# Non-zero first thresholds for the loop semaphores, and a separate release semaphore for the output buffer

A Trainium2 kernel in raw Bass, reviewed for correctness before it was run.

## The reference

~~~python
import numpy as np
import jax
import jax.numpy as jnp
def _softmax(x, axis=-1):
    return jax.nn.softmax(x, axis=axis)
def _gelu(x):
    return jax.nn.gelu(x, approximate=True)
def _silu(x):
    return jax.nn.silu(x)
def _sigmoid(x):
    return jax.nn.sigmoid(x)
def _layernorm(x, axis=-1, eps=1e-05):
    m = jnp.mean(x, axis=axis, keepdims=True)
    v = jnp.var(x, axis=axis, keepdims=True)
    return (x - m) / jnp.sqrt(v + eps)
def _scatter_add(tgt, idx, src, axis=0):
    return tgt.at[idx].add(src)
def _segment_sum(src, seg, n):
    return jax.ops.segment_sum(src, seg, n)
kernel_name = 'mk_sandwich_d1_jaxref_r2_320b6b'
def setup_inputs(seed: int=0):
    np.random.seed(seed)
    _w = jnp.asarray
    def _L0_attn_setup():
        import jax, jax.numpy as jnp
        import numpy as np
        D_MODEL = 512
        NUM_HEADS = 16
        HEAD_DIM = D_MODEL // NUM_HEADS
        ALPHA = 1.0
        key = jax.random.key(seed)
        ks = jax.random.split(key, 9)
        B, T, D = (2, 1024, D_MODEL)
        s = 1.0 / np.sqrt(D)
        inp = {'x': jax.random.normal(ks[0], (B, T, D), dtype=jnp.float32), 'Wq': jax.random.uniform(ks[1], (D, D), jnp.float32, -s, s), 'bq': jax.random.uniform(ks[2], (D,), jnp.float32, -s, s), 'Wk': jax.random.uniform(ks[3], (D, D), jnp.float32, -s, s), 'bk': jax.random.uniform(ks[4], (D,), jnp.float32, -s, s), 'Wv': jax.random.uniform(ks[5], (D, D), jnp.float32, -s, s), 'bv': jax.random.uniform(ks[6], (D,), jnp.float32, -s, s), 'Wo': jax.random.uniform(ks[7], (D, D), jnp.float32, -s, s), 'bo': jax.random.uniform(ks[8], (D,), jnp.float32, -s, s)}
        return inp
    _L0_attn_in = _L0_attn_setup()
    def _L0_ffn_setup():
        import jax, jax.numpy as jnp
        import numpy as np
        IN_FEATURES = 512
        ACT_BITS = 4
        def _hadamard(size: int) -> np.ndarray:
            h = np.array([[1.0]], dtype=np.float64)
            while h.shape[0] < size:
                h = np.block([[h, h], [h, -h]])
            return (h / np.sqrt(size)).astype(np.float32)
        def _quantize_activations(x, bits=ACT_BITS):
            pos = 2 ** (bits - 1) - 1
            neg = 2 ** (bits - 1)
            scale = jnp.clip(jnp.max(jnp.abs(jax.lax.stop_gradient(x)), axis=-1, keepdims=True), 1e-05) / pos
            q = jnp.clip(jnp.round(x / scale), -neg, pos) * scale
            return x + jax.lax.stop_gradient(q - x)
        def _ternary_quantize_ste(w):
            scale = jnp.clip(jnp.mean(jnp.abs(jax.lax.stop_gradient(w)), axis=1, keepdims=True), 1e-05)
            n = w / scale
            tern = jnp.where(n > 0.5, 1.0, jnp.where(n < -0.5, -1.0, 0.0))
            q = tern * scale
            return w + jax.lax.stop_gradient(q - w)
        key = jax.random.key(seed)
        k1, k2 = jax.random.split(key)
        x = jax.random.normal(k1, (8, 4096, IN_FEATURES), dtype=jnp.float32)
        bound = 1.0 / np.sqrt(IN_FEATURES)
        weight = jax.random.uniform(k2, (512, IN_FEATURES), dtype=jnp.float32, minval=-bound, maxval=bound)
        return {'x': x, 'weight': weight}
    _L0_ffn_in = _L0_ffn_setup()
    _d = {'L0_attn_x': _L0_attn_in['x'], 'L0_attn_Wq': _L0_attn_in['Wq'], 'L0_attn_bq': _L0_attn_in['bq'], 'L0_attn_Wk': _L0_attn_in['Wk'], 'L0_attn_bk': _L0_attn_in['bk'], 'L0_attn_Wv': _L0_attn_in['Wv'], 'L0_attn_bv': _L0_attn_in['bv'], 'L0_attn_Wo': _L0_attn_in['Wo'], 'L0_attn_bo': _L0_attn_in['bo'], 'L0_ffn_weight': _L0_ffn_in['weight']}
    _x0 = _d['L0_attn_x']
    _d['L0_attn_x'] = jax.random.normal(jax.random.fold_in(jax.random.key(seed), 1), (8, 1024, 512), dtype=_x0.dtype)
    del _x0
    return _d
def reference(L0_attn_x, L0_attn_Wq, L0_attn_bq, L0_attn_Wk, L0_attn_bk, L0_attn_Wv, L0_attn_bv, L0_attn_Wo, L0_attn_bo, L0_ffn_weight):
    def _L0_attn_ref(x, Wq, bq, Wk, bk, Wv, bv, Wo, bo):
        import jax, jax.numpy as jnp
        import numpy as np
        D_MODEL = 512
        NUM_HEADS = 16
        HEAD_DIM = D_MODEL // NUM_HEADS
        ALPHA = 1.0
        B, T, D = x.shape
        H, hd = (NUM_HEADS, HEAD_DIM)
        def split_heads(y):
            return y.reshape(B, T, H, hd).transpose(0, 2, 1, 3)
        Q = split_heads(x @ Wq.T + bq)
        K = split_heads(x @ Wk.T + bk)
        V = split_heads(x @ Wv.T + bv)
        scores = jnp.einsum('bhid,bhjd->bhij', Q, K) / jnp.sqrt(jnp.float32(hd))
        t = jnp.arange(T)
        delta = t[:, None] - t[None, :]
        causal_mask = delta < 0
        decay = jnp.where(causal_mask, 0.0, -delta.astype(jnp.float32) ** ALPHA)
        scores = jnp.where(causal_mask, -jnp.inf, scores) + decay
        attn = jax.nn.softmax(scores, axis=-1)
        out = jnp.einsum('bhij,bhjd->bhid', attn, V)
        out = out.transpose(0, 2, 1, 3).reshape(B, T, D)
        return out @ Wo.T + bo
    def _L0_ffn_ref(x, weight):
        import jax, jax.numpy as jnp
        import numpy as np
        IN_FEATURES = 512
        ACT_BITS = 4
        def _hadamard(size: int) -> np.ndarray:
            h = np.array([[1.0]], dtype=np.float64)
            while h.shape[0] < size:
                h = np.block([[h, h], [h, -h]])
            return (h / np.sqrt(size)).astype(np.float32)
        def _quantize_activations(x, bits=ACT_BITS):
            pos = 2 ** (bits - 1) - 1
            neg = 2 ** (bits - 1)
            scale = jnp.clip(jnp.max(jnp.abs(jax.lax.stop_gradient(x)), axis=-1, keepdims=True), 1e-05) / pos
            q = jnp.clip(jnp.round(x / scale), -neg, pos) * scale
            return x + jax.lax.stop_gradient(q - x)
        def _ternary_quantize_ste(w):
            scale = jnp.clip(jnp.mean(jnp.abs(jax.lax.stop_gradient(w)), axis=1, keepdims=True), 1e-05)
            n = w / scale
            tern = jnp.where(n > 0.5, 1.0, jnp.where(n < -0.5, -1.0, 0.0))
            q = tern * scale
            return w + jax.lax.stop_gradient(q - w)
        H = jnp.asarray(_hadamard(IN_FEATURES))
        xh = x @ H
        xq = _quantize_activations(xh)
        wq = _ternary_quantize_ste(weight)
        return jnp.einsum('bsi,oi->bso', xq, wq)
    x = L0_attn_x
    x = x + _layernorm(_L0_attn_ref(_layernorm(x, axis=-1), L0_attn_Wq, L0_attn_bq, L0_attn_Wk, L0_attn_bk, L0_attn_Wv, L0_attn_bv, L0_attn_Wo, L0_attn_bo), axis=-1)
    x = x + _layernorm(_L0_ffn_ref(_layernorm(x, axis=-1), L0_ffn_weight), axis=-1)
    return x
_drawn_inputs = setup_inputs
def setup_inputs(seed=0):
    import zlib
    import numpy as np
    out = dict(_drawn_inputs(seed))
    spreads = {}
    factors = {}
    for name, (base, spread) in spreads.items():
        noise = np.random.default_rng([zlib.crc32(name.encode()), seed]).standard_normal(out[name].shape)
        drawn = base * np.exp(spread * noise) if base else spread * noise
        out[name] = jnp.asarray(drawn.astype(out[name].dtype))
    for name, factor in factors.items():
        out[name] = (out[name] * factor).astype(out[name].dtype)
    return out
~~~

## The kernel before

This version passed the check below.

~~~python
from contextlib import ExitStack
import concourse.bass as bass
from concourse import mybir
P = 128
B, T, D = 8, 1024, 512
NH, HD = 16, 32
TT = T // P
KC = D // P
HALF = T // 2
EPS = 1e-5
QMAX = 7.0
ROUND = 1.5 * 2.0 ** 23
SCALE = float(HD) ** -0.5
HAD = float(D) ** -0.5
LOW = -3.0e38
ALU = mybir.AluOpType
ACT = mybir.ActivationFunctionType
F32 = mybir.dt.float32
BF16 = mybir.dt.bfloat16
AX_X = mybir.AxisListType.X
def halves(lo, hi):
    return [(a, b) for a, b in ((lo, min(hi, HALF)), (max(lo, HALF), hi)) if a < b]
def general_path(nc, x, wqT, wkT, wvT, woT, bq, bk, bv, bo, wff, hadamard, identity, decay, maskT, rank3, out):
    with ExitStack() as ctx:
        def sb(name, shape, dt):
            return ctx.enter_context(nc.sbuf_tensor("g_" + name, shape, dt))
        def sem(name):
            return ctx.enter_context(nc.semaphore("g_" + name))
        bank = ctx.enter_context(nc.psum_tensor("g_bank", [P, 2 * T], F32))
        headout = ctx.enter_context(nc.psum_tensor("g_headout", [P, T], F32))
        sums = ctx.enter_context(nc.psum_tensor("g_sums", [P, T], F32))
        w_sb = {n: sb("w" + n, [P, KC, D], F32) for n in "qkvo"}
        had = sb("had", [P, KC, D], F32)
        ident = sb("ident", [P, P], F32)
        identb = sb("identb", [P, P], BF16)
        ones = sb("ones", [P, P], F32)
        decay_sb = sb("decay", [P, T], F32)
        maskT_sb = sb("maskT", [P, P], F32)
        key_rows = sb("key_rows", [P, T], F32)
        query_rows = sb("query_rows", [P, T], F32)
        bqk = sb("bqk", [P, 2, KC], F32)
        bqs = sb("bqs", [P, KC], F32)
        bv_bc = sb("bv_bc", [P, D], F32)
        bo_bc = sb("bo_bc", [P, D], F32)
        ffscale_bc = sb("ffscale_bc", [P, D], F32)
        tern = sb("tern", [P, KC, D], BF16)
        ternT = sb("ternT", [P, KC, D], BF16)
        ffcol = sb("ffcol", [P, 4, KC], F32)
        X = sb("X", [P, TT, D], F32)
        Y = sb("Y", [P, TT, D], F32)
        xT = sb("xT", [P, KC, T], F32)
        QT = sb("QT", [P, KC, T], F32)
        KT = sb("KT", [P, KC, T], F32)
        V = sb("V", [P, TT, D], F32)
        OT = sb("OT", [P, KC, T], F32)
        PT = sb("PT", [P, 2, T], F32)
        recip = sb("recip", [P, T], F32)
        norm = sb("norm", [P, 2, D], F32)
        q16 = V[:, 0:TT // 2, :].bitcast(BF16).rearrange("p a n -> p (a n)").rearrange("p (t n) -> p t n", n=D)
        qT = OT[:, 0:KC // 2, :].bitcast(BF16).rearrange("p a n -> p (a n)").rearrange("p (c n) -> p c n", n=T)
        bnst = sb("bnst", [P, TT, 6], F32)
        mv = sb("mv", [P, TT, 2], F32)
        veps = sb("veps", [P, TT], F32)
        rstd = sb("rstd", [P, TT], F32)
        minus_half = sb("minus_half", [P, TT], F32)
        rowmax = sb("rowmax", [P, 2, TT], F32)
        amax = sb("amax", [P, TT], F32)
        qscale = sb("qscale", [P, TT], F32)
        qinv = sb("qinv", [P, TT], F32)
        qscale2 = sb("qscale2", [P, TT], F32)
        consts_in = sem("consts_in")
        ffw_in = sem("ffw_in")
        pool_consts = sem("pool_consts")
        identb_made = sem("identb_made")
        ff_sums = sem("ff_sums")
        ff_step = sem("ff_step")
        tern_turned = sem("tern_turned")
        tern_kept = sem("tern_kept")
        ffscale_spread = sem("ffscale_spread")
        ffscale_kept = sem("ffscale_kept")
        bqs_made = sem("bqs_made")
        x_in = sem("x_in")
        out_done = sem("out_done")
        final = sem("final")
        stats = sem("stats")
        veps_done = sem("veps_done")
        rstd_done = sem("rstd_done")
        normed = sem("normed")
        filled = sem("filled")
        act_kept = sem("act_kept")
        dve_kept = sem("dve_kept")
        scored = sem("scored")
        max_found = sem("max_found")
        max_turned = sem("max_turned")
        max_row = sem("max_row")
        keyed = sem("keyed")
        expd = sem("expd")
        pv_done = sem("pv_done")
        recip_done = sem("recip_done")
        head_done = sem("head_done")
        dve_step = sem("dve_step")
        dve_waited = sem("dve_waited")
        jobs = ([("turn1", "act")] * TT + [("qk", "act")] * (2 * KC * 2) + [("v", "dve")] * TT
                + [("y", "dve")] * TT + [("turn2", "act")] * TT + [("h", "dve")] * TT
                + [("turnq", "act")] * TT + [("f", "dve")] * TT)
        JOBS = len(jobs)
        KEPT = {e: sum(1 for _, k in jobs if k == e) for e in ("act", "dve")}
        kept_sem = {"act": act_kept, "dve": dve_kept}
        first = {}
        for n, (name, _) in enumerate(jobs):
            first.setdefault(name, n)
        def kept_by(n):
            e = jobs[n][1]
            return e, sum(1 for _, k in jobs[:n + 1] if k == e)
        def slot(n):
            return bank[:, (n % 4) * D:(n % 4 + 1) * D]
        block = ctx.enter_context(nc.Block())
        @block.sync
        def _(sp):
            n = 0
            for name, src in (("q", wqT), ("k", wkT), ("v", wvT), ("o", woT)):
                sp.dma_start(w_sb[name][:], src.rearrange("(c p) n -> p c n", p=P)).then_inc(consts_in, 16)
            sp.dma_start(had[:], hadamard.rearrange("(c p) n -> p c n", p=P)).then_inc(consts_in, 16)
            sp.dma_start(ident[:], identity).then_inc(consts_in, 16)
            sp.dma_start(decay_sb[:], decay).then_inc(consts_in, 16)
            sp.dma_start(maskT_sb[:], maskT).then_inc(consts_in, 16)
            sp.dma_start(key_rows[:], rank3[0]).then_inc(consts_in, 16)
            sp.dma_start(query_rows[:], rank3[1]).then_inc(consts_in, 16)
            with nc.allow_non_contiguous_dma(reason="two bias columns of 2 KiB"):
                sp.dma_start(bqk[:, 0, :], bq.rearrange("(c p) -> p c", p=P)).then_inc(consts_in, 16)
                sp.dma_start(bqk[:, 1, :], bk.rearrange("(c p) -> p c", p=P)).then_inc(consts_in, 16)
            sp.dma_start(bv_bc[:], bv.partition_broadcast(P)).then_inc(consts_in, 16)
            sp.dma_start(bo_bc[:], bo.partition_broadcast(P)).then_inc(consts_in, 16)
            sp.dma_start(Y[:, 0:KC, :], wff.rearrange("(c p) n -> p c n", p=P)).then_inc(ffw_in, 16)
            with sp.Fori(0, B) as b:
                sp.wait_ge(final, b * TT)
                sp.dma_start(X[:], x[bass.ds(b, 1)].rearrange("a (t p) n -> p (a t) n", p=P)).then_inc(x_in, 16)
                for t in range(TT):
                    sp.wait_ge(final, b * TT + (t + 1))
                    sp.dma_start(out[bass.ds(b, 1), t * P:(t + 1) * P, :].rearrange("a p n -> p (a n)"),
                                 Y[:, t, :]).then_inc(out_done, 16)
            sp.wait_ge(out_done, 16 * TT * B)
        CONSTS = 16 * 14
        @block.gpsimd
        def _(pool):
            nc.gpsimd.memset(ones[:], 1.0).then_inc(pool_consts, 1)
            nc.gpsimd.memset(minus_half[:], -0.5).then_inc(pool_consts, 1)
            pool.wait_ge(pool_consts, 2)
            with pool.Fori(0, B) as b:
                for n in range(1, 5):
                    pool.wait_ge(veps_done, b * 4 + n)
                    nc.gpsimd.tensor_tensor(rstd[:], veps[:], minus_half[:], ALU.pow).then_inc(rstd_done, 1)
        @block.scalar
        def _(act):
            act.wait_ge(consts_in, CONSTS)
            act.wait_ge(ffw_in, 16)
            nc.scalar.activation(bqs[:], bqk[:, 0, :], ACT.Copy, scale=SCALE).then_inc(bqs_made, 1)
            nc.scalar.activation(identb[:], ident[:], ACT.Copy).then_inc(identb_made, 1)
            for c in range(KC):
                if c >= 2:
                    act.wait_ge(ff_sums, c - 1)
                nc.scalar.activation(PT[:, c % 2, 0:D], Y[:, c, :], ACT.Abs,
                                     accum_out=ffcol[:, 0, c:c + 1]).then_inc(ff_sums, 1)
            for c in range(KC):
                act.wait_ge(tern_turned, c + 1)
                nc.scalar.activation(ternT[:, c, :], bank[:, c * D:c * D + D // 2].bitcast(BF16),
                                     ACT.Copy).then_inc(tern_kept, 1)
            act.wait_ge(ffscale_spread, 1)
            nc.scalar.activation(ffscale_bc[:], headout[:, 0:D], ACT.Copy).then_inc(ffscale_kept, 1)
            act.wait_ge(bqs_made, 1)
            with act.Fori(0, B) as b:
                def keep(n, dst, src, func=ACT.Copy, **kw):
                    act.wait_ge(filled, b * JOBS + (n + 1))
                    nc.scalar.activation(dst, src, func, **kw).then_inc(act_kept, 1)
                for t in range(TT):
                    n = first["turn1"] + t
                    keep(n, xT[:, :, t * P:(t + 1) * P], slot(n).rearrange("p (c n) -> p c n", c=KC))
                for m in range(2):
                    for c in range(KC):
                        for half in range(2):
                            n = first["qk"] + (m * KC + c) * 2 + half
                            keep(n, (QT, KT)[m][:, c, half * HALF:(half + 1) * HALF], slot(n), ACT.Identity,
                                 bias=(bqs[:, c:c + 1] if m == 0 else bqk[:, 1, c:c + 1]),
                                 scale=(SCALE if m == 0 else 1.0))
                for h in range(NH):
                    act.wait_ge(max_turned, b * NH + (h + 1))
                    r = h % 4
                    nc.scalar.activation(query_rows[r * HD:r * HD + 1, :], sums[0:1, :], ACT.Copy,
                                         scale=-1.0).then_inc(max_row, 1)
                    for J in range(TT):
                        n = h * TT + J
                        act.wait_ge(keyed, b * NH * TT + (n + 1))
                        if h or J >= 2:
                            act.wait_ge(pv_done, b * NH * TT + (n - 1))
                        else:
                            act.wait_ge(pv_done, b * NH * TT)
                        nc.scalar.activation(PT[:, J % 2, J * P:T], bank[:, (J % 2) * T + J * P:(J % 2 + 1) * T],
                                             ACT.Exp).then_inc(expd, 1)
                for t in range(TT):
                    n = first["turn2"] + t
                    keep(n, xT[:, :, t * P:(t + 1) * P], slot(n).rearrange("p (c n) -> p c n", c=KC))
                for t in range(TT):
                    n = first["turnq"] + t
                    keep(n, qT[:, :, t * P:(t + 1) * P],
                         slot(n)[:, 0:D // 2].bitcast(BF16).rearrange("p (c n) -> p c n", c=KC))
        @block.vector
        def _(dve):
            nstep = [0]
            def link(ins):
                nstep[0] += 1
                ins.then_inc(ff_step, 1)
                dve.wait_ge(ff_step, nstep[0])
            dve.wait_ge(consts_in, CONSTS)
            dve.wait_ge(ffw_in, 16)
            dve.wait_ge(ff_sums, KC)
            link(nc.vector.tensor_scalar(ffcol[:, 1, :], ffcol[:, 0, :], 1.0 / D, 1e-5, ALU.mult, ALU.max))
            link(nc.vector.tensor_scalar(ffcol[:, 2, :], ffcol[:, 1, :], 0.5, None, ALU.mult))
            link(nc.vector.tensor_scalar(ffcol[:, 3, :], ffcol[:, 1, :], -0.5, None, ALU.mult))
            for c in range(KC):
                link(nc.vector.tensor_scalar(V[:, c, :], Y[:, c, :], ffcol[:, 3, c:c + 1], None, ALU.is_lt))
                link(nc.vector.scalar_tensor_tensor(tern[:, c, :], Y[:, c, :], ffcol[:, 2, c:c + 1], V[:, c, :],
                                                    ALU.is_gt, ALU.subtract))
            for c in range(KC):
                link(nc.vector.tensor_scalar(V[:, KC, c * P:(c + 1) * P], ident[:], ffcol[:, 1, c:c + 1],
                                             None, ALU.mult))
            with dve.Fori(0, B) as b:
                STEPS = 4 * (2 * TT) + 2 * TT + 6 * TT + 3 + TT
                step = [0]
                def note(ins):
                    step[0] += 1
                    ins.then_inc(dve_step, 1)
                def settled():
                    dve.wait_ge(dve_step, b * STEPS + step[0])
                def take_wait():
                    dve.sem_inc(dve_waited, 1)
                def statistics(src):
                    for t in range(TT):
                        note(nc.vector.bn_stats(bnst[:, t, :], src[:, t, :]))
                    settled()
                    take_wait()
                    for t in range(TT):
                        note(nc.vector.bn_aggr(mv[:, t, :], bnst[:, t, :]))
                    settled()
                def rstd_of(n):
                    nc.vector.tensor_scalar(veps[:], mv[:, :, 1], EPS, None, ALU.add).then_inc(veps_done, 1)
                    dve.wait_ge(rstd_done, b * 4 + n)
                def turn_in(stage, base):
                    for t in range(TT):
                        if t >= 2:
                            dve.wait_ge(filled, b * JOBS + (first[stage] + t - 1))
                        nc.vector.tensor_scalar(norm[:, t % 2, :], X[:, t, :], mv[:, t, 0:1], rstd[:, t:t + 1],
                                                ALU.subtract, ALU.mult).then_inc(normed, 1)
                dve.wait_ge(x_in, b * 16 + 16)
                statistics(X)
                rstd_of(1)
                turn_in("turn1", 0)
                for t in range(TT):
                    n = first["v"] + t
                    dve.wait_ge(filled, b * JOBS + (n + 1))
                    nc.vector.tensor_tensor(V[:, t, :], slot(n), bv_bc[:], ALU.add).then_inc(dve_kept, 1)
                for h in range(NH):
                    g, r = divmod(h, 4)
                    rows = slice(r * HD, (r + 1) * HD)
                    for I in range(TT):
                        n = h * TT + I
                        W = (I + 1) * P
                        s = bank[:, (I % 2) * T:(I % 2) * T + W]
                        dve.wait_ge(scored, b * NH * TT + (n + 1))
                        if h >= 2:
                            dve.wait_ge(max_turned, b * NH + (h - 1))
                        dst = Y[:, 2 * (I % 4):2 * (I % 4) + 2, :].rearrange("p a n -> p (a n)")[:, 0:W]
                        if h == 0 and I < 4:
                            dve.wait_ge(out_done, b * 16 * TT)
                        else:
                            dve.wait_ge(max_found, b * NH * TT + (max(n - 3, 0)))
                        take_wait()
                        nc.vector.tensor_tensor_reduce(out=dst, in0=s, in1=decay_sb[:, T - W:T], scale=1.0,
                                                       scalar=LOW, op0=ALU.add, op1=ALU.max,
                                                       accum_out=rowmax[:, h % 2, I:I + 1]).then_inc(max_found, 1)
                    dve.wait_ge(pv_done, b * NH * TT + (h + 1) * TT)
                    nc.vector.reciprocal(recip[rows, :], sums[rows, :]).then_inc(recip_done, 1)
                    dve.wait_ge(recip_done, b * NH + (h + 1))
                    nc.vector.tensor_tensor(OT[rows, g, :], headout[rows, :], recip[rows, :],
                                            ALU.mult).then_inc(head_done, 1)
                dve.wait_ge(max_found, b * NH * TT + NH * TT)
                for t in range(TT):
                    n = first["y"] + t
                    dve.wait_ge(filled, b * JOBS + (n + 1))
                    nc.vector.tensor_tensor(Y[:, t, :], slot(n), bo_bc[:], ALU.add).then_inc(dve_kept, 1)
                dve.wait_ge(dve_kept, b * KEPT["dve"] + kept_by(first["y"] + TT - 1)[1])
                statistics(Y)
                rstd_of(2)
                for t in range(TT):
                    note(nc.vector.tensor_scalar(Y[:, t, :], Y[:, t, :], mv[:, t, 0:1], rstd[:, t:t + 1],
                                                 ALU.subtract, ALU.mult))
                settled()
                for t in range(TT):
                    note(nc.vector.tensor_tensor(X[:, t, :], X[:, t, :], Y[:, t, :], ALU.add))
                settled()
                statistics(X)
                rstd_of(3)
                turn_in("turn2", 0)
                for t in range(TT):
                    n = first["h"] + t
                    dve.wait_ge(filled, b * JOBS + (n + 1))
                    col = slice(t, t + 1)
                    note(nc.vector.tensor_reduce(amax[:, col], slot(n), AX_X, ALU.max,
                                                 apply_absolute_value=True))
                    settled()
                    note(nc.vector.tensor_scalar(amax[:, col], amax[:, col], HAD, 1e-5, ALU.mult, ALU.max))
                    settled()
                    note(nc.vector.tensor_scalar(qscale[:, col], amax[:, col], 1.0 / QMAX, None, ALU.mult))
                    settled()
                    note(nc.vector.reciprocal(qinv[:, col], qscale[:, col]))
                    settled()
                    note(nc.vector.tensor_scalar(qinv[:, col], qinv[:, col], HAD, None, ALU.mult))
                    settled()
                    note(nc.vector.tensor_scalar(norm[:, t % 2, :], slot(n), qinv[:, col], ROUND,
                                                 ALU.mult, ALU.add))
                    settled()
                    nc.vector.tensor_scalar(q16[:, t, :], norm[:, t % 2, :], ROUND, QMAX,
                                            ALU.subtract, ALU.min).then_inc(dve_kept, 1)
                note(nc.vector.tensor_tensor(qscale2[:], qscale[:], qscale[:], ALU.mult))
                dve.wait_ge(dve_kept, b * KEPT["dve"] + kept_by(first["h"] + TT - 1)[1])
                for t in range(TT):
                    n = first["f"] + t
                    dve.wait_ge(filled, b * JOBS + (n + 1))
                    nc.vector.tensor_tensor(Y[:, t, :], slot(n), ffscale_bc[:], ALU.mult).then_inc(dve_kept, 1)
                dve.wait_ge(dve_kept, b * KEPT["dve"] + KEPT["dve"])
                statistics(Y)
                note(nc.vector.tensor_tensor(mv[:, :, 1], mv[:, :, 1], qscale2[:], ALU.mult))
                settled()
                rstd_of(4)
                note(nc.vector.tensor_tensor(qinv[:], rstd[:], qscale[:], ALU.mult))
                settled()
                for t in range(TT):
                    note(nc.vector.tensor_scalar(Y[:, t, :], Y[:, t, :], mv[:, t, 0:1], qinv[:, t:t + 1],
                                                 ALU.subtract, ALU.mult))
                settled()
                for t in range(TT):
                    nc.vector.tensor_tensor(Y[:, t, :], Y[:, t, :], X[:, t, :], ALU.add).then_inc(final, 1)
                dve.wait_ge(final, b * TT + TT)
                assert step[0] == STEPS, (step[0], STEPS)
        @block.tensor
        def _(pe):
            pe.wait_ge(pool_consts, 1)
            pe.wait_ge(consts_in, CONSTS)
            pe.wait_ge(identb_made, 1)
            for k in range(KC):
                for c in range(KC):
                    pe.wait_ge(ff_step, 3 + 2 * (c + 1))
                    mm = pe.transpose(bank[:, k * D:k * D + D // 2].bitcast(BF16)[:, c * P:(c + 1) * P],
                                      tern[:, c, k * P:(k + 1) * P], identb[:])
                mm.then_inc(tern_turned, 1)
            pe.wait_ge(ff_step, 3 + 3 * KC)
            for c in range(KC):
                mm = pe.matmul(headout[:, c * P:(c + 1) * P], ones[:], V[:, KC, c * P:(c + 1) * P],
                               start=True, stop=True)
            mm.then_inc(ffscale_spread, 1)
            pe.wait_ge(tern_kept, KC)
            pe.wait_ge(ffscale_kept, 1)
            with pe.Fori(0, B) as b:
                def claim(n):
                    if n >= 4:
                        e, k = kept_by(n - 4)
                        pe.wait_ge(kept_sem[e], b * KEPT[e] + k)
                    else:
                        e = jobs[JOBS - 4 + n][1]
                        pe.wait_ge(kept_sem[e], b * KEPT[e])
                def product(n, lhs, rhs):
                    claim(n)
                    for k in range(KC):
                        mm = pe.matmul(slot(n), lhs(k), rhs(k), start=(k == 0), stop=(k == KC - 1))
                    mm.then_inc(filled, 1)
                def turn(stage, done, per, src, depth, idn, view):
                    for t in range(TT):
                        n = first[stage] + t
                        claim(n)
                        pe.wait_ge(done, b * per[0] + per[1] + (t + 1))
                        for k in range(KC):
                            mm = pe.transpose(view(slot(n))[:, k * P:(k + 1) * P],
                                              src[:, t % depth, k * P:(k + 1) * P], idn[:])
                        mm.then_inc(filled, 1)
                whole = lambda s: s
                turn("turn1", normed, (2 * TT, 0), norm, 2, ident, whole)
                pe.wait_ge(act_kept, b * KEPT["act"] + TT)
                for m in range(2):
                    for c in range(KC):
                        for half in range(2):
                            product(first["qk"] + (m * KC + c) * 2 + half,
                                    lambda k: w_sb["qk"[m]][:, k, c * P:(c + 1) * P],
                                    lambda k: xT[:, k, half * HALF:(half + 1) * HALF])
                for t in range(TT):
                    product(first["v"] + t, lambda k: xT[:, k, t * P:(t + 1) * P],
                            lambda k: w_sb["v"][:, k, :])
                pe.wait_ge(act_kept, b * KEPT["act"] + kept_by(first["v"] - 1)[1])
                pe.wait_ge(dve_kept, b * KEPT["dve"] + kept_by(first["v"] + TT - 1)[1])
                for h in range(NH):
                    g, r = divmod(h, 4)
                    rows = slice(r * HD, (r + 1) * HD)
                    for I in range(TT):
                        n = h * TT + I
                        if I >= 2:
                            pe.wait_ge(max_found, b * NH * TT + (n - 1))
                        elif h:
                            pe.wait_ge(expd, b * NH * TT + (h * TT - 1 + I))
                        for lo, hi in halves(0, (I + 1) * P):
                            mm = pe.matmul(bank[:, (I % 2) * T + lo:(I % 2) * T + hi],
                                           QT[rows, g, I * P:(I + 1) * P], KT[rows, g, lo:hi],
                                           start=True, stop=True)
                        mm.then_inc(scored, 1)
                    pe.wait_ge(max_found, b * NH * TT + (h + 1) * TT)
                    if h:
                        pe.wait_ge(head_done, b * NH + h)
                    for I in range(TT):
                        mm = pe.transpose(sums[0:1, I * P:(I + 1) * P], rowmax[:, h % 2, I:I + 1], ident[:])
                    mm.then_inc(max_turned, 1)
                    pe.wait_ge(max_row, b * NH + (h + 1))
                    def weigh(J):
                        n = h * TT + J
                        pe.wait_ge(expd, b * NH * TT + (n + 1))
                        for lo, hi in halves(J * P, T):
                            pe.matmul(headout[rows, lo:hi], V[:, J, h * HD:(h + 1) * HD], PT[:, J % 2, lo:hi],
                                      start=(J == 0), stop=(J == TT - 1), skip_group_check=True)
                            mm = pe.matmul(sums[rows, lo:hi], ones[:, 0:HD], PT[:, J % 2, lo:hi],
                                           start=(J == 0), stop=(J == TT - 1), skip_group_check=True)
                        mm.then_inc(pv_done, 1)
                    for J in range(TT):
                        n = h * TT + J
                        if J >= 2:
                            pe.wait_ge(expd, b * NH * TT + (n - 1))
                        for lo, hi in halves(J * P, T):
                            dst = bank[:, (J % 2) * T + lo:(J % 2) * T + hi]
                            pe.matmul(dst, KT[rows, g, J * P:(J + 1) * P], QT[rows, g, lo:hi],
                                      start=True, stop=False)
                            mm = pe.matmul(dst, key_rows[r * HD:r * HD + 3, J * P:(J + 1) * P],
                                           query_rows[r * HD:r * HD + 3, lo:hi],
                                           start=False, stop=lo != J * P)
                            if lo == J * P:
                                mm = pe.matmul(dst[:, 0:P], ident[:], maskT_sb[:], start=False, stop=True)
                        mm.then_inc(keyed, 1)
                        if J >= 1:
                            weigh(J - 1)
                    weigh(TT - 1)
                pe.wait_ge(head_done, b * NH + NH)
                pe.wait_ge(expd, b * NH * TT + NH * TT)
                for t in range(TT):
                    product(first["y"] + t, lambda k: OT[:, k, t * P:(t + 1) * P],
                            lambda k: w_sb["o"][:, k, :])
                turn("turn2", normed, (2 * TT, TT), norm, 2, ident, whole)
                pe.wait_ge(act_kept, b * KEPT["act"] + kept_by(first["turn2"] + TT - 1)[1])
                for t in range(TT):
                    product(first["h"] + t, lambda k: xT[:, k, t * P:(t + 1) * P],
                            lambda k: had[:, k, :])
                before = kept_by(first["h"] - 1 - TT)[1]
                turn("turnq", dve_kept, (KEPT["dve"], before), q16, TT, identb,
                     lambda s: s[:, 0:D // 2].bitcast(BF16))
                pe.wait_ge(act_kept, b * KEPT["act"] + KEPT["act"])
                for t in range(TT):
                    product(first["f"] + t, lambda k: qT[:, k, t * P:(t + 1) * P],
                            lambda k: ternT[:, k, :])
def kernel(L0_attn_x, L0_attn_Wq, L0_attn_bq, L0_attn_Wk, L0_attn_bk, L0_attn_Wv, L0_attn_bv, L0_attn_Wo,
           L0_attn_bo, L0_ffn_weight):
    import numpy as np
    import concourse.bacc as bacc
    from concourse.bass_utils import run_bass_kernel_spmd as run
    def turned(w):
        return np.ascontiguousarray(np.asarray(w).T)
    sylvester = np.ones((1, 1), np.float32)
    while sylvester.shape[0] < D:
        sylvester = np.block([[sylvester, sylvester], [sylvester, -sylvester]])
    il, col = np.arange(P)[:, None], np.arange(T)[None, :] - (T - P)
    decay = np.where(col <= il, col - il, LOW).astype(np.float32)
    maskT = np.where(il <= np.arange(P)[None, :], 0.0, LOW).astype(np.float32)
    j = np.arange(T, dtype=np.float32)
    rank3 = np.zeros((2, 4, HD, T), np.float32)
    rank3[0, :, 0:3] = np.stack([np.ones_like(j), j, np.ones_like(j)])
    rank3[1, :, 1:3] = np.stack([np.ones_like(j), -j])
    rank3 = rank3.reshape(2, P, T)
    arrays = {
        "x": np.ascontiguousarray(L0_attn_x),
        "wqT": turned(L0_attn_Wq), "wkT": turned(L0_attn_Wk), "wvT": turned(L0_attn_Wv),
        "woT": turned(L0_attn_Wo),
        "bq": np.asarray(L0_attn_bq), "bk": np.asarray(L0_attn_bk), "bv": np.asarray(L0_attn_bv),
        "bo": np.asarray(L0_attn_bo),
        "wff": np.ascontiguousarray(L0_ffn_weight),
        "hadamard": sylvester, "identity": np.eye(P, dtype=np.float32), "decay": decay, "maskT": maskT, "rank3": rank3,
    }
    nc = bacc.Bacc("TRN2", target_bir_lowering=False, num_devices=1)
    args = [nc.dram_tensor(n, a.shape, mybir.dt.from_np(a.dtype), kind="ExternalInput").ap()
            for n, a in arrays.items()]
    out = nc.dram_tensor("out", (B, T, D), F32, kind="ExternalOutput").ap()
    general_path(nc, *args, out)
    r = run(nc, [arrays], core_ids=[0])
    return r.results[0]["out"]
~~~

## The change

Several waits inside the eight-trip batch loops had a threshold that is zero on the first trip. The change gives `act_kept`, `dve_kept`, `final` and `pv_done` a start value of `PRIME`, posted by the engine that owns each one just before its loop, and raises every wait on them by the same amount. The DMA semaphore `out_done` keeps its multiples of 16. The sync engine waits on it and passes the result to the vector engine through a new primed semaphore, `out_free`.

~~~diff
--- before.py
+++ after.py
@@ -12,8 +12,9 @@
 ROUND = 1.5 * 2.0 ** 23
 SCALE = float(HD) ** -0.5
 HAD = float(D) ** -0.5
 LOW = -3.0e38
+PRIME = 1
 ALU = mybir.AluOpType
 ACT = mybir.ActivationFunctionType
 F32 = mybir.dt.float32
 BF16 = mybir.dt.bfloat16
@@ -80,8 +81,9 @@
         ffscale_kept = sem("ffscale_kept")
         bqs_made = sem("bqs_made")
         x_in = sem("x_in")
         out_done = sem("out_done")
+        out_free = sem("out_free")
         final = sem("final")
         stats = sem("stats")
         veps_done = sem("veps_done")
         rstd_done = sem("rstd_done")
@@ -131,15 +133,18 @@
                 sp.dma_start(bqk[:, 1, :], bk.rearrange("(c p) -> p c", p=P)).then_inc(consts_in, 16)
             sp.dma_start(bv_bc[:], bv.partition_broadcast(P)).then_inc(consts_in, 16)
             sp.dma_start(bo_bc[:], bo.partition_broadcast(P)).then_inc(consts_in, 16)
             sp.dma_start(Y[:, 0:KC, :], wff.rearrange("(c p) n -> p c n", p=P)).then_inc(ffw_in, 16)
+            sp.sem_inc(out_free, PRIME)
             with sp.Fori(0, B) as b:
-                sp.wait_ge(final, b * TT)
+                sp.wait_ge(final, b * TT + PRIME)
                 sp.dma_start(X[:], x[bass.ds(b, 1)].rearrange("a (t p) n -> p (a t) n", p=P)).then_inc(x_in, 16)
                 for t in range(TT):
-                    sp.wait_ge(final, b * TT + (t + 1))
+                    sp.wait_ge(final, b * TT + (t + 1 + PRIME))
                     sp.dma_start(out[bass.ds(b, 1), t * P:(t + 1) * P, :].rearrange("a p n -> p (a n)"),
                                  Y[:, t, :]).then_inc(out_done, 16)
+                sp.wait_ge(out_done, (b + 1) * (16 * TT))
+                sp.sem_inc(out_free, 1)
             sp.wait_ge(out_done, 16 * TT * B)
         CONSTS = 16 * 14
         @block.gpsimd
         def _(pool):
@@ -167,8 +172,9 @@
                                      ACT.Copy).then_inc(tern_kept, 1)
             act.wait_ge(ffscale_spread, 1)
             nc.scalar.activation(ffscale_bc[:], headout[:, 0:D], ACT.Copy).then_inc(ffscale_kept, 1)
             act.wait_ge(bqs_made, 1)
+            act.sem_inc(act_kept, PRIME)
             with act.Fori(0, B) as b:
                 def keep(n, dst, src, func=ACT.Copy, **kw):
                     act.wait_ge(filled, b * JOBS + (n + 1))
                     nc.scalar.activation(dst, src, func, **kw).then_inc(act_kept, 1)
@@ -190,11 +196,11 @@
                     for J in range(TT):
                         n = h * TT + J
                         act.wait_ge(keyed, b * NH * TT + (n + 1))
                         if h or J >= 2:
-                            act.wait_ge(pv_done, b * NH * TT + (n - 1))
+                            act.wait_ge(pv_done, b * NH * TT + (n - 1 + PRIME))
                         else:
-                            act.wait_ge(pv_done, b * NH * TT)
+                            act.wait_ge(pv_done, b * NH * TT + PRIME)
                         nc.scalar.activation(PT[:, J % 2, J * P:T], bank[:, (J % 2) * T + J * P:(J % 2 + 1) * T],
                                              ACT.Exp).then_inc(expd, 1)
                 for t in range(TT):
                     n = first["turn2"] + t
@@ -222,8 +228,10 @@
                                                     ALU.is_gt, ALU.subtract))
             for c in range(KC):
                 link(nc.vector.tensor_scalar(V[:, KC, c * P:(c + 1) * P], ident[:], ffcol[:, 1, c:c + 1],
                                              None, ALU.mult))
+            dve.sem_inc(dve_kept, PRIME)
+            dve.sem_inc(final, PRIME)
             with dve.Fori(0, B) as b:
                 STEPS = 4 * (2 * TT) + 2 * TT + 6 * TT + 3 + TT
                 step = [0]
                 def note(ins):
@@ -269,16 +277,16 @@
                         if h >= 2:
                             dve.wait_ge(max_turned, b * NH + (h - 1))
                         dst = Y[:, 2 * (I % 4):2 * (I % 4) + 2, :].rearrange("p a n -> p (a n)")[:, 0:W]
                         if h == 0 and I < 4:
-                            dve.wait_ge(out_done, b * 16 * TT)
+                            dve.wait_ge(out_free, b + PRIME)
                         else:
                             dve.wait_ge(max_found, b * NH * TT + (max(n - 3, 0)))
                         take_wait()
                         nc.vector.tensor_tensor_reduce(out=dst, in0=s, in1=decay_sb[:, T - W:T], scale=1.0,
                                                        scalar=LOW, op0=ALU.add, op1=ALU.max,
                                                        accum_out=rowmax[:, h % 2, I:I + 1]).then_inc(max_found, 1)
-                    dve.wait_ge(pv_done, b * NH * TT + (h + 1) * TT)
+                    dve.wait_ge(pv_done, b * NH * TT + ((h + 1) * TT + PRIME))
                     nc.vector.reciprocal(recip[rows, :], sums[rows, :]).then_inc(recip_done, 1)
                     dve.wait_ge(recip_done, b * NH + (h + 1))
                     nc.vector.tensor_tensor(OT[rows, g, :], headout[rows, :], recip[rows, :],
                                             ALU.mult).then_inc(head_done, 1)
@@ -286,9 +294,9 @@
                 for t in range(TT):
                     n = first["y"] + t
                     dve.wait_ge(filled, b * JOBS + (n + 1))
                     nc.vector.tensor_tensor(Y[:, t, :], slot(n), bo_bc[:], ALU.add).then_inc(dve_kept, 1)
-                dve.wait_ge(dve_kept, b * KEPT["dve"] + kept_by(first["y"] + TT - 1)[1])
+                dve.wait_ge(dve_kept, b * KEPT["dve"] + kept_by(first["y"] + TT - 1)[1] + PRIME)
                 statistics(Y)
                 rstd_of(2)
                 for t in range(TT):
                     note(nc.vector.tensor_scalar(Y[:, t, :], Y[:, t, :], mv[:, t, 0:1], rstd[:, t:t + 1],
@@ -320,14 +328,14 @@
                     settled()
                     nc.vector.tensor_scalar(q16[:, t, :], norm[:, t % 2, :], ROUND, QMAX,
                                             ALU.subtract, ALU.min).then_inc(dve_kept, 1)
                 note(nc.vector.tensor_tensor(qscale2[:], qscale[:], qscale[:], ALU.mult))
-                dve.wait_ge(dve_kept, b * KEPT["dve"] + kept_by(first["h"] + TT - 1)[1])
+                dve.wait_ge(dve_kept, b * KEPT["dve"] + kept_by(first["h"] + TT - 1)[1] + PRIME)
                 for t in range(TT):
                     n = first["f"] + t
                     dve.wait_ge(filled, b * JOBS + (n + 1))
                     nc.vector.tensor_tensor(Y[:, t, :], slot(n), ffscale_bc[:], ALU.mult).then_inc(dve_kept, 1)
-                dve.wait_ge(dve_kept, b * KEPT["dve"] + KEPT["dve"])
+                dve.wait_ge(dve_kept, b * KEPT["dve"] + KEPT["dve"] + PRIME)
                 statistics(Y)
                 note(nc.vector.tensor_tensor(mv[:, :, 1], mv[:, :, 1], qscale2[:], ALU.mult))
                 settled()
                 rstd_of(4)
@@ -338,9 +346,9 @@
                                                  ALU.subtract, ALU.mult))
                 settled()
                 for t in range(TT):
                     nc.vector.tensor_tensor(Y[:, t, :], Y[:, t, :], X[:, t, :], ALU.add).then_inc(final, 1)
-                dve.wait_ge(final, b * TT + TT)
+                dve.wait_ge(final, b * TT + (TT + PRIME))
                 assert step[0] == STEPS, (step[0], STEPS)
         @block.tensor
         def _(pe):
             pe.wait_ge(pool_consts, 1)
@@ -358,16 +366,17 @@
                                start=True, stop=True)
             mm.then_inc(ffscale_spread, 1)
             pe.wait_ge(tern_kept, KC)
             pe.wait_ge(ffscale_kept, 1)
+            pe.sem_inc(pv_done, PRIME)
             with pe.Fori(0, B) as b:
                 def claim(n):
                     if n >= 4:
                         e, k = kept_by(n - 4)
-                        pe.wait_ge(kept_sem[e], b * KEPT[e] + k)
+                        pe.wait_ge(kept_sem[e], b * KEPT[e] + k + PRIME)
                     else:
                         e = jobs[JOBS - 4 + n][1]
-                        pe.wait_ge(kept_sem[e], b * KEPT[e])
+                        pe.wait_ge(kept_sem[e], b * KEPT[e] + PRIME)
                 def product(n, lhs, rhs):
                     claim(n)
                     for k in range(KC):
                         mm = pe.matmul(slot(n), lhs(k), rhs(k), start=(k == 0), stop=(k == KC - 1))
@@ -382,9 +391,9 @@
                                               src[:, t % depth, k * P:(k + 1) * P], idn[:])
                         mm.then_inc(filled, 1)
                 whole = lambda s: s
                 turn("turn1", normed, (2 * TT, 0), norm, 2, ident, whole)
-                pe.wait_ge(act_kept, b * KEPT["act"] + TT)
+                pe.wait_ge(act_kept, b * KEPT["act"] + TT + PRIME)
                 for m in range(2):
                     for c in range(KC):
                         for half in range(2):
                             product(first["qk"] + (m * KC + c) * 2 + half,
@@ -392,10 +401,10 @@
                                     lambda k: xT[:, k, half * HALF:(half + 1) * HALF])
                 for t in range(TT):
                     product(first["v"] + t, lambda k: xT[:, k, t * P:(t + 1) * P],
                             lambda k: w_sb["v"][:, k, :])
-                pe.wait_ge(act_kept, b * KEPT["act"] + kept_by(first["v"] - 1)[1])
-                pe.wait_ge(dve_kept, b * KEPT["dve"] + kept_by(first["v"] + TT - 1)[1])
+                pe.wait_ge(act_kept, b * KEPT["act"] + kept_by(first["v"] - 1)[1] + PRIME)
+                pe.wait_ge(dve_kept, b * KEPT["dve"] + kept_by(first["v"] + TT - 1)[1] + PRIME)
                 for h in range(NH):
                     g, r = divmod(h, 4)
                     rows = slice(r * HD, (r + 1) * HD)
                     for I in range(TT):
@@ -447,16 +456,16 @@
                 for t in range(TT):
                     product(first["y"] + t, lambda k: OT[:, k, t * P:(t + 1) * P],
                             lambda k: w_sb["o"][:, k, :])
                 turn("turn2", normed, (2 * TT, TT), norm, 2, ident, whole)
-                pe.wait_ge(act_kept, b * KEPT["act"] + kept_by(first["turn2"] + TT - 1)[1])
+                pe.wait_ge(act_kept, b * KEPT["act"] + kept_by(first["turn2"] + TT - 1)[1] + PRIME)
                 for t in range(TT):
                     product(first["h"] + t, lambda k: xT[:, k, t * P:(t + 1) * P],
                             lambda k: had[:, k, :])
-                before = kept_by(first["h"] - 1 - TT)[1]
+                before = kept_by(first["h"] - 1 - TT)[1] + PRIME
                 turn("turnq", dve_kept, (KEPT["dve"], before), q16, TT, identb,
                      lambda s: s[:, 0:D // 2].bitcast(BF16))
-                pe.wait_ge(act_kept, b * KEPT["act"] + KEPT["act"])
+                pe.wait_ge(act_kept, b * KEPT["act"] + KEPT["act"] + PRIME)
                 for t in range(TT):
                     product(first["f"] + t, lambda k: qT[:, k, t * P:(t + 1) * P],
                             lambda k: ternT[:, k, :])
 def kernel(L0_attn_x, L0_attn_Wq, L0_attn_bq, L0_attn_Wk, L0_attn_bk, L0_attn_Wv, L0_attn_bv, L0_attn_Wo,
~~~

## The check

The check is the build for the chip, then a run in the instruction-level simulator with its race detector on. The run must end, and the outputs must be finite and agree with the reference within bounds. The ways it can end:

A. it passes
B. a data race: two accesses to the same memory (SBUF, PSUM or DRAM) that nothing orders, a PSUM bank conflict among them
C. a semaphore race: a wait that different increments can meet, or an increment or clear that is not ordered with a wait and can change what the wait sees
D. deadlock or hang: instructions wait on each other for ever, whether the build finds the cycle, the simulator stops, or the run times out
E. NaN or inf turns up in an output or on the way
F. wrong values: finite, but they differ from the reference by more than the check allows
G. a read of memory that was never written or still holds another tile's data, or an access out of bounds
H. the build refuses the kernel: no space, an operand or instruction that the hardware rules do not allow, or a check of the builder such as low-precision accumulation
I. the chip stops the program with an error

## The review, before the run

**Shifted counts (highest risk).** A wait left unshifted would pass one event early, and a wait shifted on an unprimed semaphore might never be met. Each primed semaphore was followed through all its waits.

- `final`: the prime, then 8 per trip. Sync waits for `b * TT + PRIME` and `b * TT + (t + 1 + PRIME)`, vector for `b * TT + (TT + PRIME)`. All three are shifted.
- `act_kept`: 40 per trip (8 turn1, 16 qk, 8 turn2, 8 turnq), ending at 321. `claim` is shifted in both branches. The four direct waits on the tensor engine (after turn1, before the heads, after turn2, before f) are shifted too.
- `dve_kept`: 32 per trip, ending at 257. Vector's three waits and the tensor engine's wait before the heads are shifted. The `turnq` path is indirect: `before = kept_by(first["h"] - 1 - TT)[1] + PRIME` is 16 + 1, so `turn` waits for 32b + 17 + (t + 1). That is exactly the count once the h job for tile t is kept.
- `pv_done`: 128 per trip. Scalar needs n − 1 earlier weighings and waits for `n - 1 + PRIME`. The h = 0, J < 2 branch waits for 128b + 1. Vector waits for `(h + 1) * TT + PRIME`.
- `normed`, `filled`, `expd`, `max_found`, `keyed` and `head_done` are not primed and their waits are unchanged.

**Y reuse across trips.** The output DMAs read `Y`, and the next trip's `tensor_tensor_reduce` overwrites it. The order is now DMA, then `sp.wait_ge(out_done, (b + 1) * (16 * TT))`, then `sp.sem_inc(out_free, 1)`, then `dve.wait_ge(out_free, b + PRIME)`. At trip b vector needs b + 1, which is the prime plus b finished trips. The `out_done` target is the full total of all DMAs issued so far, so partial completions of several DMAs cannot meet it early. The ninth `out_free` increment is not awaited by anyone and releases nothing.

**X reuse.** The load into `X` still follows all 8 final adds of the previous trip. It now also follows the output drain, which costs overlap but not correctness.

**Do the primes release something early?** The Trainium skill's PSUM page says a sequencer-only increment does not show that earlier engine work has completed. None of the five primes is used that way. Vector's two come after `link` waits. The tensor engine's comes after `tern_kept` and `ffscale_kept`. Scalar's comes after `bqs_made`, and no wait takes `act_kept` = 1 as proof of data. The first `act_kept` wait is 2, which needs turn1's first copy. The in-loop `out_free` increment has its DMA wait in front of it.

**Semaphore races.** Each primed semaphore has one incrementing engine, and its prime precedes that engine's loop in program order. A threshold of 1 on `dve_kept` can only be met by the prime, because the first kept job needs a `filled` from the tensor engine. The same holds for `pv_done` through `expd`.

**Deadlock.** The tensor engine's first `claim` needs vector's prime, which needs only `consts_in`, `ffw_in`, `ff_step` and `ff_sums`. Scalar's first exp needs the tensor engine's prime, which needs `tern_kept` and `ffscale_kept`, both posted before scalar's loop. Sync's first load needs vector's `final` prime. Sync's new wait needs only DMAs it has already issued. No cycle exists.

**Build.** `sem_inc` was already used inside vector's loop. Expressions with two additions (`b * per[0] + per[1] + (t + 1)`) and chained products already built. `(b + 1) * (16 * TT)` and `b + PRIME` are the new shapes. One more semaphore stays under the 256 on the core, of which some are reserved. The largest threshold, `dve_step` at 1112, is unchanged.

**Unchanged.** PSUM slots, matmul start flags, tile shapes, dtypes and arithmetic are untouched, so bank conflicts, NaN and wrong values could come only from a miscounted wait, and none was found.

**Least trusted place:** the `out_free` relay, where DMA completion reaches vector through a sequencer increment. A close second is mixing sequencer and engine increments on one semaphore.

Chances: A 89%, B 2%, C 4%, D 2%, E 0.3%, F 0.5%, G 0.2%, H 1.7%, I 0.3%.

Forecast: A.

## The result

The version passed the check.

## Which parts matter

Each of these was run through the same check:

- the change without its part at lines 362 to 386 (from `with pe.Fori(0, B) as b:`) of the kernel before: failed with a data race ("PsumBankConflict: PSUM bank conflict (core 0): PE WRITE(g_bank) and the earlier Activation READ(g_bank) both use PSUM bank 0, partitions 0-31, and nothing orders them: the earlier instruction is Activation instruction #12 and engine PE is only synchronized with Activation instructions through #11. Two engines may not access one 2048-byte PSUM bank within the same 32-partition quadrant at the same time, reads included and whether or not their bytes overlap (here partitions 0-127 on Activation and 0-127 on PE): the bank is one single-ported RAM per partiti")
- the change without its part at lines 396 to 458 (from `pe.wait_ge(act_kept, b * KEPT["act"] + kept_by(first["v"] - 1)[1])`) of the kernel before: passed the check

## Why

The change holds because each start value and the waits that read it move by the same amount. A wait left unshifted on a primed semaphore would pass one event early. A shifted wait without its prime would come up one short.

**`claim` on the tensor engine decides.** Before a numbered job fills its PSUM slot, it waits for the read of the job four earlier, the last job to use that slot; the score matmuls of the heads use the same banks under other waits. On trip 0, `claim(4)` waits for `b * KEPT[e] + k + PRIME` = 0 + 1 + 1 = 2 on `act_kept`. That count needs the first turn1 copy.

Without the part at lines 362 to 386 the threshold is 1, and `act.sem_inc(act_kept, PRIME)` alone meets it. The tensor engine may then write slot 0 while the scalar engine still reads it.

That run failed with a `PsumBankConflict` on bank 0, with PE synchronized "with Activation instructions through #11". The scalar engine has eleven activations before its loop: one `bqs`, one `identb`, four Abs, four `ternT` and one `ffscale_bc`. If the number counts activations alone, from 1, #12 is the turn1 copy of slot 0 on the first trip, which fits the message.

The same part holds the wait after turn1, `b * KEPT["act"] + TT + PRIME`. One lower, it would leave the copy of tile 7 into `xT` open. Job 9 reads columns 512 to 1023, and `claim(9)` covers only tiles through 5. This wait was not run alone.

**The five waits at lines 396 to 458 have cover elsewhere.** Left unshifted they are each one event short, yet that run passed. Counting the jobs as turn1 0–7, qk 8–23, v 24–31, y 32–39, turn2 40–47, h 48–55, turnq 56–63 and f 64–71, the cover is as follows:

- `act_kept` before the heads: `claim(27)` already waited for job 23, the last qk copy.
- `act_kept` after turn2: `claim(51)` waits for job 47 before h tile 7 reads that block of `xT`.
- `before` in `turnq`: `claim(56)` to `claim(59)` wait for the h jobs of tiles 4 to 7, ahead of the tile each one turns.
- `act_kept` before f: `claim(67)` waits for job 63 before f tile 7 reads that block of `qT`.
- `dve_kept` before the heads: only v job 31 in slot 3 is left open. In head 0 the scores first write slot 3 at I = 5. They wait there for `max_found` 4, which vector posts after that add. `V[:, 7, :]` is read later still.

The pass agrees with this cover, but the cover itself is a count from the code. These shifts keep each wait exact without being needed for the pass.

**Output buffer.** Within each trip, `Y` is overwritten only after `dve.wait_ge(out_free, b + PRIME)`. Sync posts the matching increment after `sp.wait_ge(out_done, (b + 1) * (16 * TT))`, the total of all output DMAs issued so far. Without the `out_free` prime, vector would stop at that wait on trip 0. Sync's increment sits after output DMAs that need vector's later `final` adds, so neither could proceed (not run).

**Not settled.** The shifts on sync, scalar and vector, the `pv_done` prime and the `out_free` relay were not left out one by one. The listing does not show whether `pe.sem_inc(pv_done, PRIME)` went out with the first part. The version before also passed, so no run shows that this check needs the priming.

## On a chip

The primes and the `out_free` relay are sequencer increments, and the Trainium skill's PSUM page says such an increment does not show that earlier engine work has completed. The code puts a wait in front of the relay and uses no prime as proof of data, so the counts should carry over; no chip run is shown.

## The review in hindsight

The forecast was right. The step that decided it was following each primed semaphore through all its waits, with "`claim` is shifted in both branches" and "The first `act_kept` wait is 2, which needs turn1's first copy". The run without that part failed with a bank conflict that fits this place.

Two points are weaker. The review says that a wait left unshifted "would pass one event early" and stops there. It does not ask which waits are the only guard. Five of those it listed could be one short and the check still passed, because `claim` and `max_found` cover them.

It also named the `out_free` relay as its least trusted place, although it had marked the shifted counts, `claim` among them, as the highest risk; the failed run points to `claim`. No run left the relay out, so its place in that ranking is neither confirmed nor refuted.

## What to carry to other kernels

When a semaphore gets a start value, list every wait on it, those built in helpers and through variables included, and check that each moves by the same amount. A shared helper such as `claim` deserves the first count: here, leaving its part unshifted let the prime stand in for a real PSUM read and gave a bank conflict. A pass with some waits one short does not show that the counts are right, since other waits may cover the gap; work out which wait is the only guard.
